# Rework of the prologue (embedding, bias and weight splitting), the host weight layout, the PSUM evacuation patterns and the stage schedule of the two-layer graph kernel

A Trainium2 kernel in Tile, reviewed for correctness before it was run.

## The reference

~~~python
import numpy as np
import jax
import jax.numpy as jnp
def _softmax(x, axis=-1):
    return jax.nn.softmax(x, axis=axis)
def _gelu(x):
    return jax.nn.gelu(x, approximate=True)
def _silu(x):
    return jax.nn.silu(x)
def _sigmoid(x):
    return jax.nn.sigmoid(x)
def _layernorm(x, axis=-1, eps=1e-5):
    m = jnp.mean(x, axis=axis, keepdims=True)
    v = jnp.var(x, axis=axis, keepdims=True)
    return (x - m) / jnp.sqrt(v + eps)
def _scatter_add(tgt, idx, src, axis=0):
    return tgt.at[idx].add(src)
def _segment_sum(src, seg, n):
    return jax.ops.segment_sum(src, seg, n)
kernel_name = 'mk_adj_resnorm_d2_adj_64_36567a'
def setup_inputs(seed: int = 0):
    np.random.seed(seed)
    _w = jnp.asarray
    def _rec_inputs():
        import jax
        import jax.numpy as jnp
        _gk = jax.random.key(seed)
        x = -0.0002928 + 1 * jax.random.normal(jax.random.fold_in(_gk, 1), (8, 2048, 64), jnp.float32)
        _w = (1.0 + jnp.arange(2048, dtype=jnp.float32)) ** -0.5
        _w = _w / _w.mean()
        _pij = jnp.clip(0.00390625 * _w[:, None] * _w[None, :], 0.0, 1.0)
        _a = jax.random.uniform(jax.random.fold_in(_gk, 2), (2048, 2048)) < _pij
        _a = jnp.logical_or(_a, jnp.swapaxes(_a, -1, -2))
        _a = jnp.logical_or(_a, jnp.eye(2048, dtype=bool))
        _af = _a.astype(jnp.float32)
        _af = _af / jnp.maximum(_af.sum(-1, keepdims=True), 1.0)
        adj = _af
        return x, adj
    x, adj = _rec_inputs()
    def _L0_gnn_setup():
        import jax, jax.numpy as jnp
        import numpy as np
        key = jax.random.key(seed)
        ks = jax.random.split(key, 5)
        B, N, IN, OUT, K, D = (32, 2048, 64, 64, 3, 16)
        x = jax.random.normal(ks[0], (B, N, IN), dtype=jnp.float32)
        A = jax.random.uniform(ks[1], (N, N), dtype=jnp.float32)
        A = A / jnp.sum(A, axis=-1, keepdims=True)
        embedding = jax.random.normal(ks[2], (N, D), dtype=jnp.float32) * 0.3
        weight = jax.random.normal(ks[3], (D, K, IN, OUT), dtype=jnp.float32) * 0.1
        bias = jax.random.normal(ks[4], (D, OUT), dtype=jnp.float32) * 0.1
        return {'x': x, 'A': A, 'embedding': embedding, 'weight': weight, 'bias': bias}
    _L0_gnn_all = _L0_gnn_setup()
    _L0_gnn_in = {k: v for k, v in _L0_gnn_all.items() if k in ('embedding', 'weight', 'bias', )}
    del _L0_gnn_all
    def _L1_gnn_setup():
        import jax, jax.numpy as jnp
        import numpy as np
        CHEB_K = 3
        EMBED_DIM = 16
        DIM_IN = 64
        DIM_OUT = 64
        key = jax.random.key(seed)
        k1, k2, k3, k4, k5 = jax.random.split(key, 5)
        B, N, C, D = (32, 2048, DIM_IN, EMBED_DIM)
        x = jax.random.normal(k1, (B, N, C), dtype=jnp.float32)
        node_embeddings = jax.random.normal(k2, (N, D), dtype=jnp.float32)
        lap = jax.random.normal(k3, (N, N), dtype=jnp.float32) / jnp.sqrt(jnp.float32(N))
        weights_pool = jax.random.normal(k4, (D, CHEB_K + 1, C, DIM_OUT), dtype=jnp.float32) * 0.05
        bias_pool = jax.random.normal(k5, (D, DIM_OUT), dtype=jnp.float32) * 0.05
        return {'x': x, 'node_embeddings': node_embeddings, 'lap': lap, 'weights_pool': weights_pool, 'bias_pool': bias_pool}
    _L1_gnn_all = _L1_gnn_setup()
    _L1_gnn_in = {k: v for k, v in _L1_gnn_all.items() if k in ('node_embeddings', 'weights_pool', 'bias_pool', )}
    del _L1_gnn_all
    return {
        "x": x,
        "adj": adj,
        "L0_gnn_embedding": _L0_gnn_in["embedding"],
        "L0_gnn_weight": _L0_gnn_in["weight"],
        "L0_gnn_bias": _L0_gnn_in["bias"],
        "L1_gnn_node_embeddings": _L1_gnn_in["node_embeddings"],
        "L1_gnn_weights_pool": _L1_gnn_in["weights_pool"],
        "L1_gnn_bias_pool": _L1_gnn_in["bias_pool"],
    }
def reference(x, adj, L0_gnn_embedding, L0_gnn_weight, L0_gnn_bias, L1_gnn_node_embeddings, L1_gnn_weights_pool, L1_gnn_bias_pool):
    import jax
    import jax.numpy as jnp
    def _L0_gnn_ref(x, A, embedding, weight, bias):
        import jax, jax.numpy as jnp
        import numpy as np
        K = weight.shape[1]
        N = A.shape[-2]
        w = jnp.einsum('nd,dkio->nkio', embedding, weight)
        b = jnp.einsum('nd,do->no', embedding, bias)
        As = [jnp.eye(N, dtype=x.dtype)]
        if K > 1:
            As.append(A)
        for _ in range(2, K):
            As.append(2.0 * (A @ As[-1]) - As[-2])
        A_stack = jnp.stack(As, 0)
        x_g = jnp.einsum('knm,bmc->bnkc', A_stack, x)
        out = jnp.einsum('bnki,nkio->bno', x_g, w)
        return out + b
    def _L1_gnn_ref(x, node_embeddings, lap, weights_pool, bias_pool):
        import jax, jax.numpy as jnp
        import numpy as np
        CHEB_K = 3
        EMBED_DIM = 16
        DIM_IN = 64
        DIM_OUT = 64
        N = node_embeddings.shape[0]
        support_set = [jnp.eye(N, dtype=x.dtype), lap]
        for _ in range(2, CHEB_K):
            support_set.append(2.0 * lap @ support_set[-1] - support_set[-2])
        apt = jax.nn.softmax(jax.nn.relu(node_embeddings @ node_embeddings.T), axis=1)
        support_set.append(apt)
        supports = jnp.stack(support_set, axis=0)
        weights = jnp.einsum('nd,dkio->nkio', node_embeddings, weights_pool)
        bias = node_embeddings @ bias_pool
        x_g = jnp.einsum('knm,bmc->bknc', supports, x)
        x_g = jnp.transpose(x_g, (0, 2, 1, 3))
        out = jnp.einsum('bnki,nkio->bno', x_g, weights) + bias
        return out
    x = _layernorm(x + _L0_gnn_ref(x, adj, L0_gnn_embedding, L0_gnn_weight, L0_gnn_bias), axis=-1)
    x = _layernorm(x + _L1_gnn_ref(x, L1_gnn_node_embeddings, adj, L1_gnn_weights_pool, L1_gnn_bias_pool), axis=-1)
    return x
~~~

## The kernel before

This version passed the check below.

~~~python
from contextlib import ExitStack
import concourse.bass as bass
import concourse.tile as tile
from concourse import mybir
from concourse.masks import make_identity
from concourse._compat import with_exitstack
F32 = mybir.dt.float32
F32R = mybir.dt.float32r
AF = mybir.ActivationFunctionType
ALU = mybir.AluOpType
AX = mybir.AxisListType
P = 128
N = 2048
B = 8
C = 64
D = 16
NJ = N // P
BC = B * C
NB = 256
NBLK = N // NB
SB = NB // P
BQ = BC // P
GROUPS = NB * B // P
LN_EPS = 1e-5
V0 = C // 2
V1 = C // 4
class Pinned:
    def __init__(self, tc, engine):
        self._tc, self._engine = tc, engine
    def __getattr__(self, name):
        f = getattr(self._engine, name)
        def call(*args, **kwargs):
            return self._tc.keep_in_program_order(f(*args, **kwargs))
        return call
@with_exitstack
def two_graph_layers(ctx: ExitStack, tc: tile.TileContext, x, x_t, adj_b, layers, out):
    nc = tc.nc
    PSUM = bass.MemoryType.PSUM
    pe, dve, act, pool = (Pinned(tc, e) for e in (nc.tensor, nc.vector, nc.scalar, nc.gpsimd))
    sp = Pinned(tc, nc.sync)
    const = ctx.enter_context(tc.tile_pool(name="const", bufs=1))
    feat = ctx.enter_context(tc.tile_pool(name="feat", bufs=1))
    stream = ctx.enter_context(tc.tile_pool(name="stream", bufs=4))
    wgt = ctx.enter_context(tc.tile_pool(name="wgt", bufs=1))
    two = ctx.enter_context(tc.tile_pool(name="two", bufs=2))
    one = ctx.enter_context(tc.tile_pool(name="one", bufs=1))
    four = ctx.enter_context(tc.tile_pool(name="four", bufs=4))
    small = ctx.enter_context(tc.tile_pool(name="small", bufs=2))
    dram = ctx.enter_context(tc.tile_pool(name="dram", bufs=1, space=bass.MemoryType.DRAM))
    ps_acc = ctx.enter_context(tc.tile_pool(name="ps_acc", bufs=2, space=PSUM))
    ps_big = ctx.enter_context(tc.tile_pool(name="ps_big", bufs=2, space=PSUM))
    def heads(t):
        return t.rearrange("p (b c) -> p b c", b=B)
    def big(name):
        return ps_big.tile([P, 2, 512], F32, tag="big", name=name)
    def copy(i, dst, src, scale=None):
        if i % 2:
            act.activation(dst, src, AF.Copy, scale=scale or 1.0)
        elif scale:
            dve.tensor_scalar(dst, src, scale, None, op0=ALU.mult)
        else:
            dve.tensor_copy(dst, src)
    X = [None] * NJ
    U = [None] * NJ
    def new_x(j):
        X[j] = feat.tile([P, BC], F32, tag=f"x{j}", name=f"x{j}")
        return X[j]
    for j in range(NJ):
        nc.scalar.dma_start(out=new_x(j), in_=x[j * P:(j + 1) * P, :])
    ident = const.tile([P, P], F32, tag="ident", name="ident")
    make_identity(nc, ident)
    eps = const.tile([P, 1], F32, tag="eps", name="eps")
    nc.vector.memset(eps, LN_EPS)
    mask = const.tile([P, 4], F32, tag="mask", name="mask")
    e01 = [const.tile([P, 2, NB], F32R, tag=f"e01{i}", name=f"e01{i}") for i in range(2)]
    es = [const.tile([P, NB], F32R, tag=f"es{i}", name=f"es{i}") for i in range(2)]
    bst = [const.tile([P, C], F32R, tag=f"bst{i}", name=f"bst{i}") for i in range(2)]
    s1 = const.tile([P, N], F32R, tag="s1", name="s1")
    for t in (*e01, *bst, *es, s1):
        nc.gpsimd.memset(t.bitcast(F32), 0.0)
    cst = const.tile([P, NJ], F32, tag="cst", name="cst")
    inv = const.tile([P, NJ], F32, tag="inv", name="inv")
    def halves(a, shape, tag):
        h = one.tile(shape, F32R, tag=f"h{tag}", name="h")
        lo = one.tile(shape, F32R, tag=f"l{tag}", name="lo")
        dve.tensor_copy(h, a)
        dve.tensor_tensor(lo, a, h.bitcast(F32), op=ALU.subtract)
        return h.bitcast(F32), lo.bitcast(F32)
    estk = []
    for li, (emb_t, _, _, bias) in enumerate(layers):
        e = one.tile([P, NB], F32, tag="eraw", name="eraw")
        nc.sync.dma_start(out=e, in_=emb_t.rearrange("d (c n) -> (d c) n", c=NBLK))
        b = one.tile([D, C], F32, tag="braw", name="braw")
        nc.sync.dma_start(out=b, in_=bias)
        eh = halves(e, [P, NB], "e")
        bh = halves(b, [D, C], "b")
        ed = dram.tile([4 * D, N], F32, tag=f"ed{li}", name=f"ed{li}")
        for q in range(4):
            pool.dma_start(out=ed[q * D:(q + 1) * D, :].rearrange("d (c n) -> (d c) n", c=NBLK), in_=eh[q % 2])
            pool.dma_start(out=bst[li][q * D:(q + 1) * D, :].bitcast(F32), in_=bh[q // 2])
        if li == 1:
            for q in range(4):
                pool.dma_start(out=s1[q * D:(q + 1) * D, :].bitcast(F32),
                               in_=ed[(q // 2) * D:(q // 2 + 1) * D, :])
        estk.append(ed)
    dve.tensor_reduce(mask, ident.rearrange("p (q n b) -> p n q b", q=4, n=4), AX.XY, ALU.add)
    wd = {k: [dram.tile([P, 8, P], F32, tag=f"wd{k}{c}", name=f"wd{k[0]}{k[1]}{c}") for c in range(v // 8)]
          for k, v in {(0, 0): V0, (0, 1): V1, (1, 0): V0, (1, 1): V0}.items()}
    def split_weights(li, kk, c):
        a = one.tile([P, 8, P], F32, tag="wraw", name="wraw")
        part = slice(8 * c, 8 * c + 8)
        for h in range(2):
            for q in range(4):
                r = 64 * h + 16 * q
                act.dma_start(out=a[r:r + D, :, :], in_=layers[li][1][kk][h, :, part, :])
        if kk == 0:
            third = one.tile([P, 8, C], F32, tag="wthird", name="wthird")
            for h in range(2):
                for q in range(4):
                    r = 64 * h + 16 * q
                    act.dma_start(out=third[r:r + D, :, :], in_=layers[li][2][h, :, part, :])
            dve.tensor_tensor(a[:, :, 0:C], a[:, :, 0:C], third, op=ALU.subtract)
        s = two.tile([P, 8, P], F32R, tag="wst", name="wsplit")
        dve.tensor_copy(s, a)
        for r in (32, 96):
            dve.tensor_tensor(s[r:r + 32, :, :], a[r:r + 32, :, :], s[r:r + 32, :, :].bitcast(F32),
                              op=ALU.subtract)
        pool.dma_start(out=wd[li, kk][c], in_=s.bitcast(F32))
        return s
    bxd = {(li, j): dram.tile([NB * B, C], F32, tag=f"bx{li}{j}", name=f"bx{li}{j}")
           for li in range(2) for j in range(NBLK)}
    pd = {(li, j): dram.tile([P, GROUPS * C], F32, tag=f"pd{li}{j}", name=f"pd{li}{j}")
          for li in range(2) for j in range(NBLK)}
    x1d = [dram.tile([NB * B, C], F32, tag=f"x1d{j}", name=f"x1d{j}") for j in range(NBLK)]
    cd = [dram.tile([2, SB, P], F32, tag=f"cd{j}", name=f"cd{j}") for j in range(NBLK)]
    def rows_of(t):
        return t.rearrange("(s p) o -> p s o", p=P)
    class Stage:
        def __init__(self, n, li, kk, j):
            self.n, self.li, self.kk, self.j = n, li, kk, j
            self.half = (li, kk) == (0, 1)
            self.units = C // 2 if self.half else C
            self.e01 = e01[n % 2]
            self.t = None
        def load_e(self):
            cols = slice(self.j * NB, (self.j + 1) * NB)
            for h in range(2):
                sp.dma_start(out=self.e01[64 * h:64 * h + 64, h, :].bitcast(F32), in_=estk[self.li][:, cols])
            if self.half:
                sp.dma_start(out=es[self.j % 2][0:4 * D, :].bitcast(F32), in_=estk[1][:, cols])
            if (self.li, self.kk) == (1, 1):
                self.c = two.tile([P, 2, NB], F32, tag="c", name="c")
                sp.dma_start(out=self.c, in_=cd[self.j].rearrange("k s p -> k (s p)").partition_broadcast(P))
        def load_acc(self):
            self.acc = two.tile([P, GROUPS, C], F32, tag="acc", name="acc")
            if self.kk == 0:
                pool.dma_start(out=self.acc, in_=rows_of(bxd[self.li, self.j]))
            else:
                sp.dma_start(out=self.acc, in_=pd[self.li, self.j].rearrange("p (s o) -> p s o", o=C))
        def features(self):
            if self.t is None:
                self.t = two.tile([P, NB, B], F32, tag="t", name="t")
            return self.t
        def load_xt(self):
            t = self.features()
            sp.dma_start(out=t[0:C, :, :], in_=x_t[:, self.j * NB:(self.j + 1) * NB, :])
        def bias(self):
            ps = big("pb")
            for s in range(SB):
                pe.matmul(ps[:, s, 0:C], self.e01[:, 0, s * P:(s + 1) * P], bst[self.li], start=True, stop=True)
            for s in range(SB):
                j = SB * self.j + s
                bx = four.tile([P, BC], F32, tag="f2k", name="bx")
                dve.tensor_tensor(heads(bx), heads(X[j]), ps[:, s, None, 0:C].to_broadcast([P, B, C]), op=ALU.add)
                rows = bxd[self.li, self.j].rearrange("(n b) o -> n b o", b=B)[s * P:(s + 1) * P]
                pool.dma_start(out=rows, in_=heads(bx))
        def weights(self, g):
            if g % 4 == 0:
                if self.n == 0:
                    self.ws = split_weights(0, 0, g // 4)
                else:
                    self.ws = two.tile([P, 8, P], F32R, tag="wst", name="wst")
                    sp.dma_start(out=self.ws.bitcast(F32), in_=wd[self.li, self.kk][g // 4])
            if g == 0:
                room = wgt.tile([P, NB * C], F32, tag="w", name="w")
                self.room = room[:, NB * self.units:]
                self.w = room[:, 0:NB * self.units].rearrange("p (n o) -> p n o", n=NB)
            ps = big("pw")
            psv = ps.rearrange("p a (u n) -> p (a u) n", n=NB)
            for i in range(4):
                pe.matmul(psv[:, i, :], self.ws[:, 2 * (g % 4) + i // 2, :], self.e01[:, i % 2, :],
                          start=True, stop=True)
            dst = self.w[:, :, 4 * g:4 * g + 4]
            if g % 2 or self.half:
                act.copy(dst, psv.rearrange("p u n -> p n u"))
            else:
                dve.tensor_copy(dst.rearrange("p n u -> p u n"), psv)
        def apply(self, c):
            ps = big("po")
            s0 = 4 * c
            t = self.t.rearrange("p n b -> p (n b)")
            for s in range(4):
                for q in range(4):
                    n0 = (s0 + s) * 16 + 4 * q
                    rows, nodes = slice(n0 * B, n0 * B + 32), slice(n0, n0 + 4)
                    if self.half:
                        for h in range(2):
                            r = slice(64 * h, 64 * h + 64)
                            pe.matmul(ps[32 * q:32 * q + 32, h, s * P:(s + 1) * P], t[r, rows],
                                      self.w[r, nodes, :].rearrange("p n o -> p (n o)"), start=True, stop=True)
                    else:
                        psv = ps.rearrange("p a (s x) -> p (a s) x", s=2)
                        pe.matmul(psv[32 * q:32 * q + 32, s, :], t[:, rows],
                                  self.w[:, nodes, :].rearrange("p n o -> p (n o)"), start=True, stop=True)
            acc = self.acc[:, s0:s0 + 4, :]
            for i in range(4):
                if self.half:
                    for h in range(2):
                        dst = acc[:, :, 32 * h:32 * h + 32]
                        src = ps[:, h, :].rearrange("p (s n o) -> p s n o", s=4, n=4)[:, :, i, :]
                        dve.scalar_tensor_tensor(dst, src, mask[:, i:i + 1], dst, op0=ALU.mult, op1=ALU.add)
                else:
                    src = ps.rearrange("p a (s n o) -> p (a s) n o", s=2, n=4)[:, :, i, :]
                    dve.scalar_tensor_tensor(acc, src, mask[:, i:i + 1], acc, op0=ALU.mult, op1=ALU.add)
        def post(self, part):
            flat = self.acc.rearrange("p s o -> p (s o)")
            if self.kk == 0:
                if part == 0:
                    pool.dma_start(out=pd[self.li, self.j], in_=flat)
                return
            if part == 0:
                mean = small.tile([P, GROUPS], F32, tag="mean", name="mean")
                dve.tensor_reduce(mean, self.acc, AX.X, ALU.add)
                dve.tensor_scalar(mean, mean, 1.0 / C, None, op0=ALU.mult)
                dve.tensor_tensor(self.acc, self.acc, mean[:, :, None].to_broadcast([P, GROUPS, C]),
                                  op=ALU.subtract)
                self.sq = one.tile([P, GROUPS, C], F32, tag="sq", name="sq")
                act.activation(self.sq.rearrange("p s o -> p (s o)"), flat, AF.Square)
            elif part == 1:
                dev = small.tile([P, GROUPS], F32, tag="dev", name="dev")
                dve.tensor_reduce(dev, self.sq, AX.X, ALU.add)
                act.activation(dev, dev, AF.Sqrt, bias=eps, scale=1.0 / C)
                self.dev = dev
            else:
                rstd = small.tile([P, GROUPS], F32, tag="rstd", name="rstd")
                dve.reciprocal(rstd, self.dev)
                dve.tensor_tensor(self.acc, self.acc, rstd[:, :, None].to_broadcast([P, GROUPS, C]), op=ALU.mult)
                if self.li == 1:
                    pool.dma_start(out=rows_of(out[self.j * NB * B:(self.j + 1) * NB * B, :]), in_=self.acc)
                    return
                pool.dma_start(out=rows_of(x1d[self.j]), in_=self.acc)
                nodes = x1d[self.j].rearrange("(n b) o -> n (b o)", b=B)
                for s in range(SB):
                    pool.dma_start(out=new_x(SB * self.j + s), in_=nodes[s * P:(s + 1) * P, :])
        def turn(self, k, slabs):
            ps = big("pt")
            psv = ps.rearrange("p a (q n) -> p (a q) n", n=P)
            for s in range(SB):
                for q in range(BQ):
                    pe.transpose(psv[:, s * BQ + q, :], slabs[SB * self.j + s][:, q * P:(q + 1) * P], ident)
            t = self.features()
            for s in range(SB):
                for par in range(2):
                    src = psv[64 * par:64 * par + 64, s * BQ:(s + 1) * BQ, :]
                    dst = t[64 * k:64 * k + 64, s * P:(s + 1) * P, par::2].rearrange("p n q -> p q n")
                    copy(s, dst, src)
        def graph(self):
            if self.kk == 0:
                return [(self.product_u(), self.end_u)]
            v = (self.turned(U, self.adjacency()), self.end_v)
            return [v] if self.li == 0 else [v, (self.turned(X, self.softmax()), self.end_z)]
        def adjacency(self):
            a = None
            for m in range(NJ):
                if m % 4 == 0:
                    a = stream.tile([P, 4, NB], F32, tag="a", name="a")
                    sp.dma_start(out=a, in_=adj_b[self.j][:, m:m + 4, :])
                yield a[:, m % 4, :]
        def softmax(self):
            for m in range(NJ):
                yield self.p[m // 2][:, m % 2, :]
        def product_u(self):
            self.acc_u = ps_acc.tile([P, SB, BC], F32, tag="acc", name="pu")
            for m, a in enumerate(self.adjacency()):
                for s in range(SB):
                    pe.matmul(self.acc_u[:, s, :], a[:, s * P:(s + 1) * P], X[m],
                              start=(m == 0), stop=(m == NJ - 1))
                    yield 2
        def end_u(self):
            for s in range(SB):
                j = SB * self.j + s
                U[j] = feat.tile([P, BC], F32, tag=f"u{j}", name=f"u{j}")
                copy(s, U[j], self.acc_u[:, s, :])
        def turned(self, stationary, moving):
            self.acc_t = ps_acc.tile([P, BQ, NB], F32, tag="acc", name="pv")
            for m, a in enumerate(moving):
                for q in range(BQ):
                    pe.matmul(self.acc_t[:, q, :], stationary[m][:, q * P:(q + 1) * P], a,
                              start=(m == 0 and q % 2 == 0), stop=(m == NJ - 1 and q % 2 == 1))
                    yield 1
        def end_v(self):
            t = self.features()
            for h in range(2 if self.half else 1):
                for par in range(2):
                    src = self.acc_t[64 * par:64 * par + 64, :, :]
                    dst = t[64 * h:64 * h + 64, :, par::2]
                    if h == 0:
                        act.activation(dst, src.rearrange("p q n -> p n q"), AF.Copy, scale=2.0)
                    else:
                        dve.tensor_scalar(dst.rearrange("p n q -> p q n"), src, 2.0, None, op0=ALU.mult)
        def end_z(self):
            t = self.features()
            for par in range(2):
                r = slice(64 * par, 64 * par + 64)
                dst = t[64:128, :, par::2].rearrange("p n q -> p q n")
                dve.tensor_tensor(dst, self.acc_t[r, :, :], self.c[r, 1, None, :].to_broadcast([64, BQ, NB]),
                                  op=ALU.mult)
        def scores(self, c):
            ps = big("ps")
            for i in range(2):
                m = 2 * c + i
                pe.matmul(ps[:, 0, i * NB:(i + 1) * NB], s1[:, m * P:(m + 1) * P], self.e01[:, 0, :],
                          start=True, stop=True)
            p = four.tile([P, 2, NB], F32, tag="f2k", name="p")
            dve.scalar_tensor_tensor(p, ps[:, 0, :].rearrange("p (m n) -> p m n", m=2), 0.0,
                                     self.c[:, 0, None, :].to_broadcast([P, 2, NB]),
                                     op0=ALU.max, op1=ALU.subtract)
            act.activation(p.rearrange("p m n -> p (m n)"), p.rearrange("p m n -> p (m n)"), AF.Exp)
            self.p[c] = p
        def statistics(self, s):
            j = SB * self.j + s
            r = self.room[:, s * N:(s + 1) * N]
            for h in range(2):
                ps = big("pr")
                for i in range(2):
                    at = (2 * h + i) * 512
                    pe.matmul(ps[:, i, :], es[self.j % 2][:, s * P:(s + 1) * P], s1[:, at:at + 512],
                              start=True, stop=True)
                dve.tensor_scalar(r[:, h * 1024:(h + 1) * 1024], ps.rearrange("p a x -> p (a x)"), 0.0, None,
                                  op0=ALU.max)
            dve.tensor_reduce(cst[:, j:j + 1], r, AX.X, ALU.max)
            low = small.tile([P, 1], F32, tag="low", name="low")
            dve.tensor_scalar(low, cst[:, j:j + 1], -1.0, None, op0=ALU.mult)
            total = small.tile([P, 1], F32, tag="total", name="total")
            act.activation(r, r, AF.Exp, bias=low, accum_out=total)
            dve.reciprocal(inv[:, j:j + 1], total)
        def store_c(self):
            for k, a in enumerate((cst, inv)):
                pool.dma_start(out=cd[self.j][k].rearrange("s p -> p s"),
                               in_=a[:, SB * self.j:SB * self.j + SB])
    later = [(0, 1, c) for c in range(V1 // 8)] + [(1, k, c) for k in range(2) for c in range(V0 // 8)]
    stages = [Stage(n, n // 16, n // 8 % 2, n % 8) for n in range(32)]
    stages[0].load_e()
    plans = [{} for _ in stages]
    def put(n, i, f, *args):
        plans[n].setdefault(i, []).append((f, args))
    def spread(n, first, last, jobs):
        for i, job in enumerate(jobs):
            put(n, first + (last - first) * i // max(len(jobs) - 1, 1), *job)
    for n, st in enumerate(stages):
        follows = n + 1 < len(stages)
        turned = st.kk == 1
        at = 12 if turned else 18
        if n == 0:
            at = 36
        if follows:
            if not turned:
                put(n + 1, 8, st.turn, 1, U)
            for c in range(4):
                put(n + 1, at + c, st.apply, c)
            for k in range(3):
                put(n + 1, at + 6 + 4 * k, st.post, k)
            put(n, 30, stages[n + 1].load_e)
        jobs = [(st.weights, g) for g in range(st.units // 4)]
        start = plans[n].get("free", 20)
        if n == 0:
            spread(0, 40, 62, jobs[:6])
            spread(1, 2, 28, jobs[6:])
        elif n == 1:
            spread(1, 41, 62, jobs)
        elif st.half:
            spread(n, 20, 60, jobs)
        else:
            spread(n, 24, 62 if st.kk == 0 else 124, jobs)
        if st.kk == 0:
            put(n, 30, st.bias)
            if st.li == 0:
                put(n, 20, st.load_xt)
            else:
                put(n, 40, st.turn, 0, X)
        put(n, 36, st.load_acc)
        if st.half:
            for s in range(SB):
                put(n, 34 + 12 * s, st.statistics, s)
            put(n, 60, st.store_c)
        if (st.li, st.kk) == (1, 1):
            st.p = [None] * 8
            for c in range(8):
                put(n, 40 + 8 * c, st.scores, c)
        if n:
            for i, job in enumerate(later[2 * (n - 1):2 * n]):
                put(n, 22 + 20 * i, split_weights, *job)
    for n, st in enumerate(stages):
        done = 0
        todo = sorted(plans[n])
        def catch_up():
            while todo and todo[0] <= done:
                for f, args in plans[n][todo.pop(0)]:
                    f(*args)
        for product, end in st.graph():
            for k in product:
                done += k
                catch_up()
            end()
        done = 1000
        catch_up()
    for c in range(4):
        stages[-1].apply(c)
    for k in range(3):
        stages[-1].post(k)
def kernel(x, adj, L0_gnn_embedding, L0_gnn_weight, L0_gnn_bias,
           L1_gnn_node_embeddings, L1_gnn_weights_pool, L1_gnn_bias_pool):
    import numpy as np
    import concourse.bacc as bacc
    from concourse.bass_utils import run_bass_kernel_spmd
    def laid(a, shape, order, flat):
        return np.ascontiguousarray(np.asarray(a).reshape(shape).transpose(order)).reshape(flat)
    arrays = {
        "x": laid(x, (B, N, C), (1, 0, 2), (N, BC)),
        "x_t": laid(x, (B, N, C), (2, 1, 0), (C, N, B)),
        "adj_b": laid(adj, (NBLK, NB, NJ, P), (0, 3, 2, 1), (NBLK, P, NJ, NB)),
    }
    for li, (emb, weight, bias) in enumerate((
            (L0_gnn_embedding, L0_gnn_weight, L0_gnn_bias),
            (L1_gnn_node_embeddings, L1_gnn_weights_pool, L1_gnn_bias_pool))):
        weight = np.asarray(weight)
        arrays[f"embt{li}"] = laid(emb, (N, D), (1, 0), (D, N))
        arrays[f"bias{li}"] = laid(bias, (D, C), (0, 1), (D, C))
        arrays[f"w{li}0"] = laid(weight[:, 0:2], (D, 2, C, V0, 2), (4, 0, 3, 1, 2), (2, D, V0, P))
        arrays[f"w{li}2"] = laid(weight[:, 2], (D, C, V0, 2), (3, 0, 2, 1), (2, D, V0, C))
        if li:
            arrays["w11"] = laid(weight[:, 2:4], (D, 2, C, V0, 2), (4, 0, 3, 1, 2), (2, D, V0, P))
        else:
            arrays["w01"] = laid(weight[:, 2], (D, C, 2, V1, 2), (4, 0, 3, 2, 1), (2, D, V1, P))
    nc = bacc.Bacc("TRN2", target_bir_lowering=False, num_devices=1, dynamic_dma_scratch_size=4096)
    ap = {name: nc.dram_tensor(f"in_{name}", a.shape, mybir.dt.from_np(a.dtype), kind="ExternalInput").ap()
          for name, a in arrays.items()}
    out = nc.dram_tensor("out", (N * B, C), F32, kind="ExternalOutput").ap()
    layers = [(ap[f"embt{li}"], (ap[f"w{li}0"], ap[f"w{li}1"]), ap[f"w{li}2"], ap[f"bias{li}"])
              for li in range(2)]
    with tile.TileContext(nc) as tc:
        two_graph_layers(tc, ap["x"], ap["x_t"], ap["adj_b"], layers, out)
    r = run_bass_kernel_spmd(nc, [{f"in_{name}": a for name, a in arrays.items()}], core_ids=[0])
    return laid(r.results[0]["out"], (N, B, C), (1, 0, 2), (B, N, C))
~~~

## The change

The host now replicates each weight array four times, so a weight chunk arrives in one 128-partition DMA instead of eight 16-row ones. The first stage's split weights take the same DRAM route as every other stage's, and the prologue's scratch borrows slots from tags that are only used later. In the first eight stages, weight generation moves into the following stage's product loop, and application moves later in that loop, so the first products can start early. The PSUM evacuations in `weights`, `turn` and `end_v` go through the one `copy` helper, and these and the one in `end_z` walk nodes outermost.

~~~diff
--- before.py
+++ after.py
@@ -65,9 +65,20 @@
     def new_x(j):
         X[j] = feat.tile([P, BC], F32, tag=f"x{j}", name=f"x{j}")
         return X[j]
     for j in range(NJ):
-        nc.scalar.dma_start(out=new_x(j), in_=x[j * P:(j + 1) * P, :])
+        act.dma_start(out=new_x(j), in_=x[j * P:(j + 1) * P, :])
+    def halves(a, h, lo):
+        dve.tensor_copy(h, a)
+        dve.tensor_tensor(lo, a, h.bitcast(F32), op=ALU.subtract)
+        return h.bitcast(F32), lo.bitcast(F32)
+    raw = []
+    for li, (emb_t, _, _, bias) in enumerate(layers):
+        e = two.tile([P, NB], F32, tag="acc", name="eraw")
+        pool.dma_start(out=e, in_=emb_t.rearrange("d (c n) -> (d c) n", c=NBLK))
+        b = four.tile([D, C], F32, tag="f2k", name="braw")
+        pool.dma_start(out=b, in_=bias)
+        raw.append((e, b))
     ident = const.tile([P, P], F32, tag="ident", name="ident")
     make_identity(nc, ident)
     eps = const.tile([P, 1], F32, tag="eps", name="eps")
     nc.vector.memset(eps, LN_EPS)
@@ -79,22 +90,14 @@
     for t in (*e01, *bst, *es, s1):
         nc.gpsimd.memset(t.bitcast(F32), 0.0)
     cst = const.tile([P, NJ], F32, tag="cst", name="cst")
     inv = const.tile([P, NJ], F32, tag="inv", name="inv")
-    def halves(a, shape, tag):
-        h = one.tile(shape, F32R, tag=f"h{tag}", name="h")
-        lo = one.tile(shape, F32R, tag=f"l{tag}", name="lo")
-        dve.tensor_copy(h, a)
-        dve.tensor_tensor(lo, a, h.bitcast(F32), op=ALU.subtract)
-        return h.bitcast(F32), lo.bitcast(F32)
     estk = []
-    for li, (emb_t, _, _, bias) in enumerate(layers):
-        e = one.tile([P, NB], F32, tag="eraw", name="eraw")
-        nc.sync.dma_start(out=e, in_=emb_t.rearrange("d (c n) -> (d c) n", c=NBLK))
-        b = one.tile([D, C], F32, tag="braw", name="braw")
-        nc.sync.dma_start(out=b, in_=bias)
-        eh = halves(e, [P, NB], "e")
-        bh = halves(b, [D, C], "b")
+    for li, (e, b) in enumerate(raw):
+        hl = one.tile([P, 2, NB], F32R, tag="sq", name="hl")
+        eh = halves(e, hl[:, 0, :], hl[:, 1, :])
+        hb = four.tile([D, 2, C], F32R, tag="f2k", name="hb")
+        bh = halves(b, hb[:, 0, :], hb[:, 1, :])
         ed = dram.tile([4 * D, N], F32, tag=f"ed{li}", name=f"ed{li}")
         for q in range(4):
             pool.dma_start(out=ed[q * D:(q + 1) * D, :].rearrange("d (c n) -> (d c) n", c=NBLK), in_=eh[q % 2])
             pool.dma_start(out=bst[li][q * D:(q + 1) * D, :].bitcast(F32), in_=bh[q // 2])
@@ -106,28 +109,21 @@
     dve.tensor_reduce(mask, ident.rearrange("p (q n b) -> p n q b", q=4, n=4), AX.XY, ALU.add)
     wd = {k: [dram.tile([P, 8, P], F32, tag=f"wd{k}{c}", name=f"wd{k[0]}{k[1]}{c}") for c in range(v // 8)]
           for k, v in {(0, 0): V0, (0, 1): V1, (1, 0): V0, (1, 1): V0}.items()}
     def split_weights(li, kk, c):
+        part = slice(8 * c, 8 * c + 8)
         a = one.tile([P, 8, P], F32, tag="wraw", name="wraw")
-        part = slice(8 * c, 8 * c + 8)
-        for h in range(2):
-            for q in range(4):
-                r = 64 * h + 16 * q
-                act.dma_start(out=a[r:r + D, :, :], in_=layers[li][1][kk][h, :, part, :])
+        act.dma_start(out=a, in_=layers[li][1][kk][:, part, :])
         if kk == 0:
             third = one.tile([P, 8, C], F32, tag="wthird", name="wthird")
-            for h in range(2):
-                for q in range(4):
-                    r = 64 * h + 16 * q
-                    act.dma_start(out=third[r:r + D, :, :], in_=layers[li][2][h, :, part, :])
+            act.dma_start(out=third, in_=layers[li][2][:, part, :])
             dve.tensor_tensor(a[:, :, 0:C], a[:, :, 0:C], third, op=ALU.subtract)
-        s = two.tile([P, 8, P], F32R, tag="wst", name="wsplit")
+        s = one.tile([P, 8, P], F32R, tag="wsplit", name="wsplit")
         dve.tensor_copy(s, a)
         for r in (32, 96):
             dve.tensor_tensor(s[r:r + 32, :, :], a[r:r + 32, :, :], s[r:r + 32, :, :].bitcast(F32),
                               op=ALU.subtract)
         pool.dma_start(out=wd[li, kk][c], in_=s.bitcast(F32))
-        return s
     bxd = {(li, j): dram.tile([NB * B, C], F32, tag=f"bx{li}{j}", name=f"bx{li}{j}")
            for li in range(2) for j in range(NBLK)}
     pd = {(li, j): dram.tile([P, GROUPS * C], F32, tag=f"pd{li}{j}", name=f"pd{li}{j}")
           for li in range(2) for j in range(NBLK)}
@@ -142,11 +138,12 @@
             self.units = C // 2 if self.half else C
             self.e01 = e01[n % 2]
             self.t = None
         def load_e(self):
+            queue = pool if self.n == 0 else sp
             cols = slice(self.j * NB, (self.j + 1) * NB)
             for h in range(2):
-                sp.dma_start(out=self.e01[64 * h:64 * h + 64, h, :].bitcast(F32), in_=estk[self.li][:, cols])
+                queue.dma_start(out=self.e01[64 * h:64 * h + 64, h, :].bitcast(F32), in_=estk[self.li][:, cols])
             if self.half:
                 sp.dma_start(out=es[self.j % 2][0:4 * D, :].bitcast(F32), in_=estk[1][:, cols])
             if (self.li, self.kk) == (1, 1):
                 self.c = two.tile([P, 2, NB], F32, tag="c", name="c")
@@ -175,13 +172,10 @@
                 rows = bxd[self.li, self.j].rearrange("(n b) o -> n b o", b=B)[s * P:(s + 1) * P]
                 pool.dma_start(out=rows, in_=heads(bx))
         def weights(self, g):
             if g % 4 == 0:
-                if self.n == 0:
-                    self.ws = split_weights(0, 0, g // 4)
-                else:
-                    self.ws = two.tile([P, 8, P], F32R, tag="wst", name="wst")
-                    sp.dma_start(out=self.ws.bitcast(F32), in_=wd[self.li, self.kk][g // 4])
+                self.ws = two.tile([P, 8, P], F32R, tag="wst", name="wst")
+                sp.dma_start(out=self.ws.bitcast(F32), in_=wd[self.li, self.kk][g // 4])
             if g == 0:
                 room = wgt.tile([P, NB * C], F32, tag="w", name="w")
                 self.room = room[:, NB * self.units:]
                 self.w = room[:, 0:NB * self.units].rearrange("p (n o) -> p n o", n=NB)
@@ -189,13 +183,9 @@
             psv = ps.rearrange("p a (u n) -> p (a u) n", n=NB)
             for i in range(4):
                 pe.matmul(psv[:, i, :], self.ws[:, 2 * (g % 4) + i // 2, :], self.e01[:, i % 2, :],
                           start=True, stop=True)
-            dst = self.w[:, :, 4 * g:4 * g + 4]
-            if g % 2 or self.half:
-                act.copy(dst, psv.rearrange("p u n -> p n u"))
-            else:
-                dve.tensor_copy(dst.rearrange("p n u -> p u n"), psv)
+            copy(g if not self.half else 1, self.w[:, :, 4 * g:4 * g + 4], psv.rearrange("p u n -> p n u"))
         def apply(self, c):
             ps = big("po")
             s0 = 4 * c
             t = self.t.rearrange("p n b -> p (n b)")
@@ -261,10 +251,9 @@
             t = self.features()
             for s in range(SB):
                 for par in range(2):
                     src = psv[64 * par:64 * par + 64, s * BQ:(s + 1) * BQ, :]
-                    dst = t[64 * k:64 * k + 64, s * P:(s + 1) * P, par::2].rearrange("p n q -> p q n")
-                    copy(s, dst, src)
+                    copy(s, t[64 * k:64 * k + 64, s * P:(s + 1) * P, par::2], src.rearrange("p q n -> p n q"))
         def graph(self):
             if self.kk == 0:
                 return [(self.product_u(), self.end_u)]
             v = (self.turned(U, self.adjacency()), self.end_v)
@@ -301,21 +290,16 @@
         def end_v(self):
             t = self.features()
             for h in range(2 if self.half else 1):
                 for par in range(2):
-                    src = self.acc_t[64 * par:64 * par + 64, :, :]
-                    dst = t[64 * h:64 * h + 64, :, par::2]
-                    if h == 0:
-                        act.activation(dst, src.rearrange("p q n -> p n q"), AF.Copy, scale=2.0)
-                    else:
-                        dve.tensor_scalar(dst.rearrange("p n q -> p q n"), src, 2.0, None, op0=ALU.mult)
+                    src = self.acc_t[64 * par:64 * par + 64, :, :].rearrange("p q n -> p n q")
+                    copy(1 - h, t[64 * h:64 * h + 64, :, par::2], src, 2.0)
         def end_z(self):
             t = self.features()
             for par in range(2):
                 r = slice(64 * par, 64 * par + 64)
-                dst = t[64:128, :, par::2].rearrange("p n q -> p q n")
-                dve.tensor_tensor(dst, self.acc_t[r, :, :], self.c[r, 1, None, :].to_broadcast([64, BQ, NB]),
-                                  op=ALU.mult)
+                dve.tensor_tensor(t[64:128, :, par::2], self.acc_t[r, :, :].rearrange("p q n -> p n q"),
+                                  self.c[r, 1, :, None].to_broadcast([64, NB, BQ]), op=ALU.mult)
         def scores(self, c):
             ps = big("ps")
             for i in range(2):
                 m = 2 * c + i
@@ -350,39 +334,37 @@
                                in_=a[:, SB * self.j:SB * self.j + SB])
     later = [(0, 1, c) for c in range(V1 // 8)] + [(1, k, c) for k in range(2) for c in range(V0 // 8)]
     stages = [Stage(n, n // 16, n // 8 % 2, n % 8) for n in range(32)]
     stages[0].load_e()
+    for c in range(V0 // 8):
+        split_weights(0, 0, c)
     plans = [{} for _ in stages]
     def put(n, i, f, *args):
         plans[n].setdefault(i, []).append((f, args))
     def spread(n, first, last, jobs):
         for i, job in enumerate(jobs):
             put(n, first + (last - first) * i // max(len(jobs) - 1, 1), *job)
     for n, st in enumerate(stages):
-        follows = n + 1 < len(stages)
         turned = st.kk == 1
-        at = 12 if turned else 18
-        if n == 0:
-            at = 36
-        if follows:
+        late = n < 8
+        weights = [(st.weights, g) for g in range(st.units // 4)]
+        if late:
+            spread(n + 1, 2, 36, weights)
+        elif n == 8:
+            spread(n, 51, 62, weights)
+        elif st.half:
+            spread(n, 24, 60, weights)
+        else:
+            spread(n, 24, 62 if st.kk == 0 else 124, weights)
+        at = 38 if late else 12 if turned else 18
+        if n + 1 < len(stages):
             if not turned:
                 put(n + 1, 8, st.turn, 1, U)
             for c in range(4):
                 put(n + 1, at + c, st.apply, c)
             for k in range(3):
                 put(n + 1, at + 6 + 4 * k, st.post, k)
-            put(n, 30, stages[n + 1].load_e)
-        jobs = [(st.weights, g) for g in range(st.units // 4)]
-        start = plans[n].get("free", 20)
-        if n == 0:
-            spread(0, 40, 62, jobs[:6])
-            spread(1, 2, 28, jobs[6:])
-        elif n == 1:
-            spread(1, 41, 62, jobs)
-        elif st.half:
-            spread(n, 20, 60, jobs)
-        else:
-            spread(n, 24, 62 if st.kk == 0 else 124, jobs)
+            put(n, 44 if n < 9 else 30, stages[n + 1].load_e)
         if st.kk == 0:
             put(n, 30, st.bias)
             if st.li == 0:
                 put(n, 20, st.load_xt)
@@ -390,17 +372,16 @@
                 put(n, 40, st.turn, 0, X)
         put(n, 36, st.load_acc)
         if st.half:
             for s in range(SB):
-                put(n, 34 + 12 * s, st.statistics, s)
-            put(n, 60, st.store_c)
+                put(*((n + 1, 4 + 12 * s) if n == 8 else (n, 30 + 12 * s)), st.statistics, s)
+            put(*((n + 1, 20) if n == 8 else (n, 60)), st.store_c)
         if (st.li, st.kk) == (1, 1):
             st.p = [None] * 8
             for c in range(8):
                 put(n, 40 + 8 * c, st.scores, c)
-        if n:
-            for i, job in enumerate(later[2 * (n - 1):2 * n]):
-                put(n, 22 + 20 * i, split_weights, *job)
+        if 1 <= n <= len(later):
+            put(n, 22, split_weights, *later[n - 1])
     for n, st in enumerate(stages):
         done = 0
         todo = sorted(plans[n])
         def catch_up():
@@ -424,8 +405,10 @@
     import concourse.bacc as bacc
     from concourse.bass_utils import run_bass_kernel_spmd
     def laid(a, shape, order, flat):
         return np.ascontiguousarray(np.asarray(a).reshape(shape).transpose(order)).reshape(flat)
+    def four_times(a):
+        return np.ascontiguousarray(np.repeat(a[:, None], 4, axis=1)).reshape(P, *a.shape[2:])
     arrays = {
         "x": laid(x, (B, N, C), (1, 0, 2), (N, BC)),
         "x_t": laid(x, (B, N, C), (2, 1, 0), (C, N, B)),
         "adj_b": laid(adj, (NBLK, NB, NJ, P), (0, 3, 2, 1), (NBLK, P, NJ, NB)),
@@ -435,14 +418,14 @@
             (L1_gnn_node_embeddings, L1_gnn_weights_pool, L1_gnn_bias_pool))):
         weight = np.asarray(weight)
         arrays[f"embt{li}"] = laid(emb, (N, D), (1, 0), (D, N))
         arrays[f"bias{li}"] = laid(bias, (D, C), (0, 1), (D, C))
-        arrays[f"w{li}0"] = laid(weight[:, 0:2], (D, 2, C, V0, 2), (4, 0, 3, 1, 2), (2, D, V0, P))
-        arrays[f"w{li}2"] = laid(weight[:, 2], (D, C, V0, 2), (3, 0, 2, 1), (2, D, V0, C))
+        arrays[f"w{li}0"] = four_times(laid(weight[:, 0:2], (D, 2, C, V0, 2), (4, 0, 3, 1, 2), (2, D, V0, P)))
+        arrays[f"w{li}2"] = four_times(laid(weight[:, 2], (D, C, V0, 2), (3, 0, 2, 1), (2, D, V0, C)))
         if li:
-            arrays["w11"] = laid(weight[:, 2:4], (D, 2, C, V0, 2), (4, 0, 3, 1, 2), (2, D, V0, P))
+            arrays["w11"] = four_times(laid(weight[:, 2:4], (D, 2, C, V0, 2), (4, 0, 3, 1, 2), (2, D, V0, P)))
         else:
-            arrays["w01"] = laid(weight[:, 2], (D, C, 2, V1, 2), (4, 0, 3, 2, 1), (2, D, V1, P))
+            arrays["w01"] = four_times(laid(weight[:, 2], (D, C, 2, V1, 2), (4, 0, 3, 2, 1), (2, D, V1, P)))
     nc = bacc.Bacc("TRN2", target_bir_lowering=False, num_devices=1, dynamic_dma_scratch_size=4096)
     ap = {name: nc.dram_tensor(f"in_{name}", a.shape, mybir.dt.from_np(a.dtype), kind="ExternalInput").ap()
           for name, a in arrays.items()}
     out = nc.dram_tensor("out", (N * B, C), F32, kind="ExternalOutput").ap()
~~~

## The check

The check is the build for the chip, then a run in the instruction-level simulator with its race detector on. The run must end, and the outputs must be finite and agree with the reference within bounds. The ways it can end:

A. it passes
B. a data race: two accesses to the same memory (SBUF, PSUM or DRAM) that nothing orders, a PSUM bank conflict among them
C. a semaphore race: a wait that different increments can meet, or an increment or clear that is not ordered with a wait and can change what the wait sees
D. deadlock or hang: instructions wait on each other for ever, whether the build finds the cycle, the simulator stops, or the run times out
E. NaN or inf turns up in an output or on the way
F. wrong values: finite, but they differ from the reference by more than the check allows
G. a read of memory that was never written or still holds another tile's data, or an access out of bounds
H. the build refuses the kernel: no space, an operand or instruction that the hardware rules do not allow, or a check of the builder such as low-precision accumulation
I. the chip stops the program with an error

## The review, before the run

**Single-slot `w` (most at risk).** `wgt` has one buffer, so stage n+1's first write must follow stage n's last read in program order.
- For n<8, `spread(n + 1, 2, 36, weights)` puts stage n's weights at keys 2..36 of plan n+1, and `apply` follows at 38..41.
- Plan 8 holds stage 7's weights (2..36), its `apply` (38..41), then stage 8's weights at 51..62.
- Stage 8's `room` is read by `statistics` at keys 4 and 16 of plan 9, and its `apply` is at 12..15. Stage 9 allocates `w` at key 24.
- For n≥9, `apply` ends at 15 or 21, before 24. Stages 9..15 run `statistics` at 30 and 42, after their own `room` exists.

No cycle.

**`e01` and `es` ping-pong.** Stage n's late weights read `e01[n%2]` up to key 36 of plan n+1, and stage n+2's `load_e` rewrites it at key 44 of that plan. In plan 9, `load_e` for stage 10 at key 30 rewrites `es[0]`, and stage 8's `statistics` finish at 16. `bias` at key 30 uses the buffer loaded one plan earlier.

**Two-slot tags.**
- `acc`: stage n loads at key 36 of plan n, and its last access is `post` at 44 of plan n+1. Stage n+2 loads at key 36 of plan n+2. The two `eraw` tiles finish in the prologue.
- `t`: stage n's is last read at key 41 of plan n+1, before stage n+2 writes. Stage 8's first write is `end_v`, after key 62.
- `wst`: only one stage's weights are active at a time.

**Borrowed slots.** `hl` uses `sq` with one buffer. The second `hl` waits for the first one's pool DMAs, which come earlier in both pinned orders. `braw`, `braw`, `hb`, `hb` fill exactly four `f2k` slots and are finished before the first `bx`. Smaller tiles in a larger slot are harmless, because later users write everything they read.

**Prologue cross-waits.** ACT waits for DVE to free `wraw`. DVE waits for pool's `wd` store to free `wsplit`. Pool waits only for DVE work of the same chunk. Every edge points forward.

**DRAM producers before consumers.** All four `wd[0,0]` chunks are written before plan 0. `later` has 2+8=10 jobs at plans 1..10. Stage 8 needs those of plans 1 and 2, stage 16 those of 3..6, and stage 24 those of 7..10. `pd[0,j]` is stored in plan j+1 and loaded in plan j+8. For j=0 that is plan 1 before plan 8, and for j=7 plan 8 before plan 15.

**Layout.** `four_times` gives (2,4,D,V,·) reshaped to 128 rows, so row = 64h+16q+d, the old `r`. Rows 32..63 and 96..127 still become the low parts.

**Evacuation patterns.** `turn`, `end_v` and `weights` transpose source and destination together, so the mapping is unchanged. In `end_z`, `self.c[r, 1, :, None]` broadcasts to [64,256,4], one scale per node. Only one tensor input is in PSUM, as the Trainium skill's "PSUM — Partial Sum Buffer" requires. `end_v` still has ACT and DVE reading the same banks, serialised by dependency tracking as before.

**Space.** Per partition, in bytes: const about 15,552, feat 65,536, stream 16,384, wgt 65,536, two 36,864, one 14,336, four 8,192, small about 512. The sum is about 222,912, against 229,376−4,096=225,280. The change adds 256 bytes: `wsplit` 4,096 replaces 3,840 of prologue scratch. PSUM still uses 4+4 banks.

**Uninitialised reads.** The memsets of `e01`, `es`, `bst` and `s1` precede the partial DMAs in the trace. Moving the first `load_e` to pool keeps that dependency.

**Numerics.** The arithmetic and the float32r hi/lo split are unchanged. Stage 0's weights only gain a DRAM round trip.

The place deserving least trust is the plan 8 to plan 9 hand-over, where late weights, early weights and displaced statistics share `w`, `e01` and `es`. The keys work out there.

A 86%, B 2%, C 1%, D 4%, E 1%, F 2%, G 1%, H 3%, I 0%.

Forecast: A

## The result

The version passed the check. It also gave the right result on a Trainium2 chip.

## Which parts matter

Each of these was run through the same check:

- the change without its part at lines 69 to 96 (from `nc.scalar.dma_start(out=new_x(j), in_=x[j * P:(j + 1) * P, :])`) of the kernel before: was refused by the build ("ValueError: Not enough space for pool "four" with 8 kb per partition, max_allocated=0 in MemoryType.SB. There was 6.90625 kb per partition left /   Pool allocated at kernel.py:47 /   line 432, in kernel: two_graph_layers(tc, ap["x"], ap["x_t"], ap["adj_b"], layers, out)")
- the change without its part at lines 110 to 148 (from `a = one.tile([P, 8, P], F32, tag="wraw", name="wraw")`) of the kernel before: was refused by the build ("IndexError: too many indices for AP: access pattern is 3-dimensional, but 4 were indexed /   line 441, in kernel: two_graph_layers(tc, ap["x"], ap["x_t"], ap["adj_b"], layers, out) /   line 345, in two_graph_layers: split_weights(0, 0, c)")

## Why

Two runs with a part left out fix two points. The others follow from the code and were not run separately.

**Space.** `s = one.tile([P, 8, P], F32R, tag="wsplit", name="wsplit")` adds 4,096 bytes per partition. The old prologue scratch (`eraw`, `braw` and the four `halves` tiles) took 1,024+256+1,024+1,024+256+256 = 3,840. Keeping both was refused: pool "four" needed 8 kb and 6.90625 kb was left.

Dropping the 3.75 KiB of scratch gives 10.65625 KiB. That holds `four` and leaves 2.65625 KiB for `small`, which needs 0.5. So with both sets of tiles about 1.6 KiB (1.09375 for `four` and 0.5 for `small`) is missing, and borrowing the `acc`, `f2k` and `sq` slots more than finds it. It is safe because those tiles are read only in the prologue, before `load_acc`, `bias` and `post` first use the tags.

**Layout.** `four_times` repeats each array on a new axis after the half index, so host row 64h+16q+d equals the old `r` plus d. The lower-half subtraction over `(32, 96)` still meets q = 2 and 3. With the old `split_weights`, the build stopped with "too many indices for AP: access pattern is 3-dimensional, but 4 were indexed". The two sides must change together.

**`e01` refill.** For n < 8, stage n's weights run in plan n+1 at keys 2 to 36, and stage n+2's embeddings go into the same buffer. `put(n, 44 if n < 9 else 30, stages[n + 1].load_e)` puts the refill after key 36.

With key 30 instead, the groups at 31, 33 and 36 (g = 13, 14, 15) would follow the refill in program order. They would use another block's embeddings: finite wrong values, with every access ordered (not run). The bound must be at least 9, because plan 8 still holds stage 7's late weights.

**The single `w` slot.** In plan 8, stage 7's `apply` ends at key 41 and stage 8's weights start at 51. Had stage 8 started at 24 like the later half stages, its first write would stand before stage 7's remaining weights and `apply` in pinned order. That write would wait for stage 7's accesses to finish, and some of them are queued behind it, which is a deadlock (not run).

In plan 9, stage 8's `apply` (12 to 15) and `statistics` (4 and 16) end before stage 9 takes the slot at 24.

**Displaced statistics.** `self.room` exists only after `weights(0)`, which for stage 8 is at key 51. At key 30 of plan 8, as in the later half stages, `statistics` would use a missing attribute (not run). The new line moves it to plan 9. There `es[0]` is not refilled until key 30, and `store_c` follows at 20.

**DRAM producers.** Four `split_weights(0, 0, c)` calls precede plan 0. The ten `later` jobs fall in plans 1 to 10, each ahead of the stage (8, 16 or 24) that first reads its chunk.

**Evacuations.** Source and destination are rearranged together. In `end_z` the scale moves with them, as `self.c[r, 1, :, None]`.

The runs do not test any schedule constant, and nothing shown says whether the kernel became faster.

## On a chip

The stated result closes the main question: this version also gave the right result on a Trainium2 chip. A simulator pass alone would leave open the chip's own PSUM behaviour, which matters because `turned` sets `start` only for even `q` and relies on that matmul clearing the whole bank's bits; the Trainium skill's "PSUM — Partial Sum Buffer" gives that as measured on trn2. Nothing shown speaks to timing.

## The review in hindsight

The forecast was right. What decided it was the ledger of plan keys: late weights to 36, `apply` to 41, stage 8's weights from 51, `load_e` at 44, and statistics at 4 and 16 before stage 9 takes `w` at 24. It also named the plan 8 to plan 9 hand-over as the weakest place and closed it with numbers.

The byte sum held up as well. "The change adds 256 bytes: `wsplit` 4,096 replaces 3,840 of prologue scratch" agrees with the refused build.

One small inexactness remains. With both sets of tiles, the review's totals leave 225,280 − 218,048 = 7,232 bytes before `four`, while the tool reported 6.90625 kb, or 7,072. The count is 160 bytes optimistic for a reason nothing shown explains. The real margin is about 2,208 bytes rather than 2,368, so the conclusion stands. The review also did not say that the new tile depends on the borrowed slots, although its figures imply it.

## What to carry to other kernels

When consumers move later in a schedule, list for each reused buffer the last read and the next refill in program order, and check the stages where the rule changes, such as the first and last late ones. When a new tile enters a nearly full memory, add up every pool per partition and see which other saving it depends on. When a host layout changes, check the rank and row order of every access pattern that indexes the array.
